# Semaphore bookkeeping for the row-transform image loads, and ordering of the Pool engine's result-store loop

A Trainium2 kernel in raw Bass, reviewed for correctness before it was run.

## The reference

~~~python
import numpy as np
import jax
import jax.numpy as jnp
def _softmax(x, axis=-1):
    return jax.nn.softmax(x, axis=axis)
def _gelu(x):
    return jax.nn.gelu(x, approximate=True)
def _silu(x):
    return jax.nn.silu(x)
def _sigmoid(x):
    return jax.nn.sigmoid(x)
def _layernorm(x, axis=-1, eps=1e-5):
    m = jnp.mean(x, axis=axis, keepdims=True)
    v = jnp.var(x, axis=axis, keepdims=True)
    return (x - m) / jnp.sqrt(v + eps)
def _scatter_add(tgt, idx, src, axis=0):
    return tgt.at[idx].add(src)
def _segment_sum(src, seg, n):
    return jax.ops.segment_sum(src, seg, n)
kernel_name = 'mk_conv_preact_d2_conv_nchw8_eee07d'
def setup_inputs(seed: int = 0):
    np.random.seed(seed)
    _w = jnp.asarray
    def _rec_inputs():
        import jax
        import jax.numpy as jnp
        _gk = jax.random.key(seed)
        x = 0.5003 + 0.5 * jax.random.normal(jax.random.fold_in(_gk, 1), (32, 8, 256, 256), jnp.float32)
        return x
    x = _rec_inputs()
    def _L0_conv_setup():
        import jax, jax.numpy as jnp
        import numpy as np
        N_BITS = 8
        HIDDEN = 32
        CTX = 9 * N_BITS - 1
        key = jax.random.key(seed)
        k_z, k_w1, k_b1, k_w2, k_b2 = jax.random.split(key, 5)
        B, k, H, W = (32, N_BITS, 256, 256)
        z = (jax.random.uniform(k_z, (B, k, H, W)) < 0.5).astype(jnp.float32)
        s1 = 1.0 / np.sqrt(CTX)
        s2 = 1.0 / np.sqrt(HIDDEN)
        W1 = jax.random.uniform(k_w1, (CTX, HIDDEN), minval=-s1, maxval=s1, dtype=jnp.float32)
        b1 = jax.random.uniform(k_b1, (HIDDEN,), minval=-s1, maxval=s1, dtype=jnp.float32)
        W2 = jax.random.uniform(k_w2, (HIDDEN, N_BITS), minval=-s2, maxval=s2, dtype=jnp.float32)
        b2 = jax.random.uniform(k_b2, (N_BITS,), minval=-s2, maxval=s2, dtype=jnp.float32)
        return {'z': z, 'W1': W1, 'b1': b1, 'W2': W2, 'b2': b2}
    _L0_conv_all = _L0_conv_setup()
    _L0_conv_in = {k: v for k, v in _L0_conv_all.items() if k in ('W1', 'b1', 'W2', 'b2', )}
    del _L0_conv_all
    def _L1_conv_setup():
        import jax, jax.numpy as jnp
        import numpy as np
        G = 4
        SC = 2
        WID = 10
        M1 = 12
        M2 = 12
        B = 8
        H = 256
        W = 256
        def _gconv1x1(x, w, b):
            Bb, _, Hh, Ww = x.shape
            xg = x.reshape(Bb, G, -1, Hh, Ww)
            y = jnp.einsum('bgihw,goi->bgohw', xg, w).reshape(Bb, -1, Hh, Ww)
            return y + b[None, :, None, None]
        def _gswish(x, beta):
            Bb, C, Hh, Ww = x.shape
            xg = x.reshape(Bb, G, -1, Hh, Ww)
            sp = jax.nn.softplus(beta)[None, :, None, None, None]
            return (xg * jax.nn.sigmoid(xg * sp) / 1.1).reshape(Bb, C, Hh, Ww)
        def _spectral_conv(x, w1, w2):
            Bb, _, Hh, Ww = x.shape
            Wf = Ww // 2 + 1
            xf = jnp.fft.rfft2(x).reshape(Bb, G, WID, Hh, Wf)
            w1c = w1[..., 0] + 1j * w1[..., 1]
            w2c = w2[..., 0] + 1j * w2[..., 1]
            lo = jnp.einsum('bgixy,gioxy->bgoxy', xf[:, :, :, :M1, :M2], w1c)
            hi = jnp.einsum('bgixy,gioxy->bgoxy', xf[:, :, :, Hh - M1:, :M2], w2c)
            out_ft = jnp.zeros((Bb, G, WID, Hh, Wf), jnp.complex64)
            out_ft = out_ft.at[:, :, :, :M1, :M2].set(lo)
            out_ft = out_ft.at[:, :, :, Hh - M1:, :M2].set(hi)
            return jnp.fft.irfft2(out_ft.reshape(Bb, G * WID, Hh, Wf), s=(Hh, Ww))
        key = jax.random.key(seed)
        ks = jax.random.split(key, 12)
        scale = 1.0 / (WID * WID)
        x = jax.random.normal(ks[0], (B, G * SC, H, W), jnp.float32)
        fc0_w = jax.random.normal(ks[1], (G, WID, SC + 2), jnp.float32) * 0.1
        fc0_b = jax.random.normal(ks[2], (G * WID,), jnp.float32) * 0.01
        w_w = jax.random.normal(ks[3], (4, G, WID, WID), jnp.float32) * 0.1
        w_b = jax.random.normal(ks[4], (4, G * WID), jnp.float32) * 0.01
        sp_w1 = scale * jax.random.uniform(ks[5], (4, G, WID, WID, M1, M2, 2), jnp.float32)
        sp_w2 = scale * jax.random.uniform(ks[6], (4, G, WID, WID, M1, M2, 2), jnp.float32)
        betas = jnp.full((4, G), 0.5, jnp.float32)
        fc1_w = jax.random.normal(ks[7], (G, 128, WID), jnp.float32) * 0.05
        fc1_b = jax.random.normal(ks[8], (G * 128,), jnp.float32) * 0.01
        fc2_w = jax.random.normal(ks[9], (G, SC, 128), jnp.float32) * 0.05
        fc2_b = jax.random.normal(ks[10], (G * SC,), jnp.float32) * 0.01
        return {'x': x, 'fc0_w': fc0_w, 'fc0_b': fc0_b, 'w_w': w_w, 'w_b': w_b, 'sp_w1': sp_w1, 'sp_w2': sp_w2, 'betas': betas, 'fc1_w': fc1_w, 'fc1_b': fc1_b, 'fc2_w': fc2_w, 'fc2_b': fc2_b}
    _L1_conv_all = _L1_conv_setup()
    _L1_conv_in = {k: v for k, v in _L1_conv_all.items() if k in ('fc0_w', 'fc0_b', 'w_w', 'w_b', 'sp_w1', 'sp_w2', 'betas', 'fc1_w', 'fc1_b', 'fc2_w', 'fc2_b', )}
    del _L1_conv_all
    return {
        "x": x,
        "L0_conv_W1": _L0_conv_in["W1"],
        "L0_conv_b1": _L0_conv_in["b1"],
        "L0_conv_W2": _L0_conv_in["W2"],
        "L0_conv_b2": _L0_conv_in["b2"],
        "L1_conv_fc0_w": _L1_conv_in["fc0_w"],
        "L1_conv_fc0_b": _L1_conv_in["fc0_b"],
        "L1_conv_w_w": _L1_conv_in["w_w"],
        "L1_conv_w_b": _L1_conv_in["w_b"],
        "L1_conv_sp_w1": _L1_conv_in["sp_w1"],
        "L1_conv_sp_w2": _L1_conv_in["sp_w2"],
        "L1_conv_betas": _L1_conv_in["betas"],
        "L1_conv_fc1_w": _L1_conv_in["fc1_w"],
        "L1_conv_fc1_b": _L1_conv_in["fc1_b"],
        "L1_conv_fc2_w": _L1_conv_in["fc2_w"],
        "L1_conv_fc2_b": _L1_conv_in["fc2_b"],
    }
def reference(x, L0_conv_W1, L0_conv_b1, L0_conv_W2, L0_conv_b2, L1_conv_fc0_w, L1_conv_fc0_b, L1_conv_w_w, L1_conv_w_b, L1_conv_sp_w1, L1_conv_sp_w2, L1_conv_betas, L1_conv_fc1_w, L1_conv_fc1_b, L1_conv_fc2_w, L1_conv_fc2_b):
    import jax
    import jax.numpy as jnp
    def _L0_conv_ref(z, W1, b1, W2, b2):
        import jax, jax.numpy as jnp
        import numpy as np
        N_BITS = 8
        HIDDEN = 32
        CTX = 9 * N_BITS - 1
        B, k, H, W = z.shape
        zp = jnp.pad(z, ((0, 0), (0, 0), (1, 1), (1, 1)))
        patches = jnp.stack([zp[:, :, di:di + H, dj:dj + W] for di in range(3) for dj in range(3)], axis=2)
        mask = jnp.ones((9,), z.dtype).at[4].set(0.0)
        patches = patches * mask[None, None, :, None, None]
        feat = patches.reshape(B, k * 9, H, W).transpose(0, 2, 3, 1)[..., :9 * k - 1]
        h = jax.nn.relu(jnp.einsum('bhwc,cd->bhwd', feat, W1) + b1)
        logits = jnp.einsum('bhwd,dn->bhwn', h, W2) + b2
        return logits.transpose(0, 3, 1, 2)
    def _L1_conv_ref(x, fc0_w, fc0_b, w_w, w_b, sp_w1, sp_w2, betas, fc1_w, fc1_b, fc2_w, fc2_b):
        import jax, jax.numpy as jnp
        import numpy as np
        G = 4
        SC = 2
        WID = 10
        M1 = 12
        M2 = 12
        B = 8
        H = 256
        W = 256
        def _gconv1x1(x, w, b):
            Bb, _, Hh, Ww = x.shape
            xg = x.reshape(Bb, G, -1, Hh, Ww)
            y = jnp.einsum('bgihw,goi->bgohw', xg, w).reshape(Bb, -1, Hh, Ww)
            return y + b[None, :, None, None]
        def _gswish(x, beta):
            Bb, C, Hh, Ww = x.shape
            xg = x.reshape(Bb, G, -1, Hh, Ww)
            sp = jax.nn.softplus(beta)[None, :, None, None, None]
            return (xg * jax.nn.sigmoid(xg * sp) / 1.1).reshape(Bb, C, Hh, Ww)
        def _spectral_conv(x, w1, w2):
            Bb, _, Hh, Ww = x.shape
            Wf = Ww // 2 + 1
            xf = jnp.fft.rfft2(x).reshape(Bb, G, WID, Hh, Wf)
            w1c = w1[..., 0] + 1j * w1[..., 1]
            w2c = w2[..., 0] + 1j * w2[..., 1]
            lo = jnp.einsum('bgixy,gioxy->bgoxy', xf[:, :, :, :M1, :M2], w1c)
            hi = jnp.einsum('bgixy,gioxy->bgoxy', xf[:, :, :, Hh - M1:, :M2], w2c)
            out_ft = jnp.zeros((Bb, G, WID, Hh, Wf), jnp.complex64)
            out_ft = out_ft.at[:, :, :, :M1, :M2].set(lo)
            out_ft = out_ft.at[:, :, :, Hh - M1:, :M2].set(hi)
            return jnp.fft.irfft2(out_ft.reshape(Bb, G * WID, Hh, Wf), s=(Hh, Ww))
        Bb, _, Hh, Ww = x.shape
        gridx = jnp.broadcast_to(jnp.linspace(0.0, 1.0, Hh)[:, None], (Hh, Ww))
        gridy = jnp.broadcast_to(jnp.linspace(0.0, 1.0, Ww)[None, :], (Hh, Ww))
        grid = jnp.stack([gridx, gridy], axis=0)
        xg = x.reshape(Bb, G, SC, Hh, Ww)
        gridb = jnp.broadcast_to(grid[None, None], (Bb, G, 2, Hh, Ww))
        h = jnp.concatenate([xg, gridb], axis=2).reshape(Bb, G * (SC + 2), Hh, Ww)
        h = _gconv1x1(h, fc0_w, fc0_b)
        for i in range(4):
            h1 = _spectral_conv(h, sp_w1[i], sp_w2[i])
            h2 = _gconv1x1(h, w_w[i], w_b[i])
            h = h1 + h2
            if i < 3:
                h = _gswish(h, betas[i])
        h = _gswish(_gconv1x1(h, fc1_w, fc1_b), betas[3])
        return _gconv1x1(h, fc2_w, fc2_b)
    def _gn(v, G=4, eps=1e-5):
        B_, C_, H_, W_ = v.shape
        g = v.reshape(B_, G, C_ // G, H_, W_)
        m = jnp.mean(g, axis=(2, 3, 4), keepdims=True)
        s = jnp.var(g, axis=(2, 3, 4), keepdims=True)
        return ((g - m) / jnp.sqrt(s + eps)).reshape(v.shape)
    def _ln_c(v, eps=1e-6):
        m = jnp.mean(v, axis=1, keepdims=True)
        s = jnp.var(v, axis=1, keepdims=True)
        return (v - m) / jnp.sqrt(s + eps)
    def _ln_t(v, eps=1e-5):
        m = jnp.mean(v, axis=-1, keepdims=True)
        s = jnp.var(v, axis=-1, keepdims=True)
        return (v - m) / jnp.sqrt(s + eps)
    def _to_tokens(v):
        B_, C_, H_, W_ = v.shape
        return v.reshape(B_, C_, H_ * W_).transpose(0, 2, 1)
    def _from_tokens(t, like):
        B_, C_, H_, W_ = like.shape
        return t.transpose(0, 2, 1).reshape(B_, C_, H_, W_)
    x = x + _L0_conv_ref(_gn(x), L0_conv_W1, L0_conv_b1, L0_conv_W2, L0_conv_b2)
    x = x + _L1_conv_ref(_gn(x), L1_conv_fc0_w, L1_conv_fc0_b, L1_conv_w_w, L1_conv_w_b, L1_conv_sp_w1, L1_conv_sp_w2, L1_conv_betas, L1_conv_fc1_w, L1_conv_fc1_b, L1_conv_fc2_w, L1_conv_fc2_b)
    return x
_drawn_inputs = setup_inputs
def setup_inputs(seed=0):
    import zlib
    import numpy as np
    out = dict(_drawn_inputs(seed))
    spreads = {'L1_conv_betas': (0.5, 0.6)}
    factors = {'L1_conv_fc0_w': 8.0,
     'L1_conv_fc0_b': 8.0,
     'L1_conv_w_w': 8.0,
     'L1_conv_w_b': 8.0,
     'L1_conv_sp_w1': 8.0,
     'L1_conv_sp_w2': 46.034,
     'L1_conv_fc1_w': 8.0,
     'L1_conv_fc1_b': 62.758,
     'L1_conv_fc2_w': 8.0,
     'L1_conv_fc2_b': 200.0}
    for name, (base, spread) in spreads.items():
        noise = np.random.default_rng([zlib.crc32(name.encode()), seed]).standard_normal(out[name].shape)
        drawn = base * np.exp(spread * noise) if base else spread * noise
        out[name] = jnp.asarray(drawn.astype(out[name].dtype))
    for name, factor in factors.items():
        out[name] = (out[name] * factor).astype(out[name].dtype)
    return out
~~~

## The kernel before

This version failed with a data race:

~~~text
RaceCondition: Single-core race (core 0)
WRITE(idle) without proper synchronization with prior op WRITE(idle) which is Pool instruction #11, but this WRITE is only synchronized with Pool instructions through #7.
Prior Instruction I-2724 :  PL TensorTensor wait:S[result_ready]>=R[Pool_tmp_2721] out=[dt.float32@idle_set:[[1, 128], [1, 1]]] in=[dt.float32@power_set:[[1, 128], [1, 1]], dt.float32@power_set:[[1, 128], [1, 1]]] op=AluOpType.add 
Current Instruction I-2724 :  PL TensorTensor wait:S[result_ready]>=R[Pool_tmp_2721] out=[dt.float32@idle_set:[[1, 128], [1, 1]]] in=[dt.float32@power_set:[[1, 128], [1, 1]], dt.float32@power_set:[[1, 128], [1, 1]]] op=AluOpType.add 
~~~

~~~python
from contextlib import ExitStack
import numpy as np
import concourse.bass as bass
from concourse import mybir
from concourse.alu_op_type import AluOpType as ALU
F32 = mybir.dt.float32
F32R = mybir.dt.float32r
ACT = mybir.ActivationFunctionType
AXIS = mybir.AxisListType
C, H, W = 8, 256, 256
HID = 32
G, SC, WID = 4, 2, 10
CH = G * WID
LAYERS = 4
KX, KY = 24, 12
FF = 128
PIX = H * W
ROW2 = 2 * W
PAD = W + 2
NBLK, BROWS, BSTEP = 3, 88, 84
PAIRS = BROWS // 2
BPIX = BROWS * W
CHUNKS = 8
XGRP = 11
FCH = 4
NFC = PAIRS // FCH
EPS = 1e-5
SHRINK = 1.1
def fourier_tables():
    kx = np.concatenate([np.arange(KX // 2), np.arange(-KX // 2, 0)])
    ky = np.arange(KY)
    row = 2 * np.pi / H * np.outer(np.arange(H), kx)
    col = 2 * np.pi / W * np.outer(np.arange(W), ky)
    fwd_row = np.concatenate([np.cos(row), -np.sin(row)], 1).reshape(2, 128, 2 * KX).transpose(1, 0, 2)
    c, s = np.cos(col), np.sin(col)
    from_re = np.concatenate([np.stack([c, s], -1).reshape(W, -1), np.stack([-s, c], -1).reshape(W, -1)], 1)
    from_im = np.concatenate([np.stack([s, -c], -1).reshape(W, -1), np.stack([c, s], -1).reshape(W, -1)], 1)
    fwd_col = np.stack([from_re, from_im], 1).reshape(2, 128, 2, 4 * KY).transpose(1, 0, 2, 3)
    inv_row = np.zeros((128, 2, H))
    for g in range(G):
        inv_row[32 * g:32 * g + KX, 0] = np.cos(row).T
        inv_row[32 * g:32 * g + KX, 1] = np.sin(row).T
    weight = np.where(ky == 0, 1.0, 2.0)[:, None] / (H * W)
    inv_col = np.zeros((32 * NBLK, W))
    for k in range(NBLK):
        inv_col[32 * k:32 * k + KY] = weight * c.T
        inv_col[32 * k + KY:32 * k + 2 * KY] = -weight * s.T
    f = lambda a: np.ascontiguousarray(a, np.float32)
    return f(fwd_row), f(fwd_col), f(inv_row), f(inv_col)
def grid_rows():
    gx = np.linspace(0.0, 1.0, H, dtype=np.float32)
    gy = np.linspace(0.0, 1.0, W, dtype=np.float32)
    rows = [np.repeat(gx[BSTEP * k:BSTEP * k + BROWS], W) for k in range(NBLK)]
    return np.stack([*rows, np.tile(gy, BROWS)]).astype(np.float32)
def group_mean():
    g = (np.arange(128) % C) // SC
    return np.where(g[:, None] == g[None], G / 128.0, 0.0).astype(np.float32)
def split_signs():
    s = np.zeros((3 * CH, 3), np.float32)
    s[CH:2 * CH, 0] = 1.0
    s[2 * CH:, 1] = -1.0
    s[:CH, 2] = -1.0
    s[CH:, 2] = 1.0
    return s
def program(nc, nb, x, conv1_w, conv1_b, conv2_w, conv2_b, lift_w, lift_b, mix_w, mix_b, spec_w, betas, fc1_w, fc1_b,
          fc2_w, fc2_b, fwd_row, fwd_col, inv_row, inv_col, grid, gmean, signs, out):
    with ExitStack() as ctx:
        def sb(name, shape, dt=F32):
            return ctx.enter_context(nc.sbuf_tensor(name, shape, dt))
        def sem(name):
            return ctx.enter_context(nc.semaphore(name))
        zpad = nc.dram_tensor("zpad", [C, H + 2, PAD], F32, kind="Internal")
        x1_d = nc.dram_tensor("x1_d", [C, H, W], F32, kind="Internal")
        x1n_d = nc.dram_tensor("x1n_d", [C, H, W], F32, kind="Internal")
        h_d = nc.dram_tensor("h_d", [CH, H, W], F32, kind="Internal")
        hmem = sb("hmem", [128, BPIX])
        h = hmem[0:NBLK * CH, :]
        xt = hmem[:, 0:4096]
        x1t = hmem[:, 4096:8192]
        zt = hmem[:, 8192:12288]
        col = [hmem[:, 12288 + 4096 * n:16384 + 4096 * n] for n in range(2)]
        hid = [hmem[:, 20480 + 512 * n:20992 + 512 * n] for n in range(2)]
        arena = sb("arena", [128, 6144])
        xc = arena[0:28, 0:XGRP * ROW2]
        himg = [arena[:, 2560 * n:2560 * n + 2560] for n in range(2)]
        prod = arena[:, 0:2400]
        s1 = sb("s1", [128, 2 * 2 * WID * 128])
        s1v = s1[:, :].rearrange("p (h r c m) -> p h r c m", h=2, r=2, c=WID)
        z3 = [arena[0:3 * CH, 2048 * n:2048 * n + 2048] for n in range(3)]
        fsb = arena[:, 2400:2880].rearrange("p (c f) -> p c f", c=WID)
        act = [s1[:, 1024 * n:1024 * n + 1024] for n in range(2)]
        high = s1[0:3 * CH, 2048:3072]
        xr = s1[0:96, 3072:3584]
        ob = s1[0:96, 3584:4096]
        split = [sb(f"split{n}", [3 * CH, 1024], F32R) for n in range(2)]
        gst = sb("gst", [32 * NBLK, BROWS * NBLK * CH])
        gstv = gst[:, :].rearrange("p (y c) -> p y c", c=NBLK * CH)
        wspec = sb("wspec", [128, WID * WID * 2 * KY])
        c1w = sb("c1w", [128, 64]); c1b = sb("c1b", [128, 1]); c2w = sb("c2w", [128, 32]); c2b = sb("c2b", [128, 1])
        liftw = sb("liftw", [28, NBLK * CH]); hb = sb("hb", [NBLK * CH, 1 + LAYERS])
        mixw = sb("mixw", [NBLK * CH, LAYERS, NBLK * CH])
        mixl = sb("mixl", [NBLK * CH, NBLK * CH])
        layb = sb("layb", [NBLK * CH, 2])
        power = sb("power", [128, 1])
        idle = sb("idle", [128, 1])
        beta = sb("beta", [128, 12]); sp = sb("sp", [128, 12]); spt = sb("spt", [128, 12]); rsp = sb("rsp", [128, 12])
        fscale = sb("fscale", [128, LAYERS])
        f1w = sb("f1w", [3 * CH, G * FF], F32R); f1b = sb("f1b", [128, G])
        f2w = sb("f2w", [128, G, FCH, 32]); f2b = sb("f2b", [128, 1])
        fwdr = sb("fwdr", [128, 2, 2 * KX]); fwdc = sb("fwdc", [128, 2, 2, 4 * KY])
        invr = sb("invr", [128, 2, H]); invc = sb("invc", [32 * NBLK, W])
        gm = sb("gm", [128, 128]); sg = sb("sg", [3 * CH, 3])
        stats = sb("stats", [128, CHUNKS, 6]); mv = sb("mv", [128, 8])
        ot = sb("ot", [128, 2, 12, 32])
        PS = ctx.enter_context(nc.psum_tensor("PS", [128, 8, 512], F32))
        gnps = PS[:, 7, :]
        s_w = sem("weights_loaded"); s_set = sem("setup_vector"); s_sact = sem("setup_scalar")
        s_zero = sem("border_zeroed")
        s_x = sem("x_loaded"); s_stin = sem("stats_in"); s_stps = sem("stats_summed"); s_var = sem("variance")
        s_rstd = sem("rstd"); s_z = sem("z_ready"); s_zst = sem("z_stored")
        s_col = [sem("col0_loaded"), sem("col1_loaded")]
        s_mm1 = sem("conv1_done"); s_relu = sem("relu_done"); s_mm2 = sem("conv2_done"); s_x1 = sem("x1_chunk")
        s_x1st = sem("x1_stored"); s_xc = sem("lift_input")
        s_row = sem("rows_summed"); s_hrow = sem("rows_ready"); s_hst = sem("h_stored")
        s_himg = [sem("image0_loaded"), sem("image1_loaded")]; s_wsp = sem("spectral_weights")
        s_st1 = sem("row_transform"); s_s1ev = sem("row_transform_kept"); s_st2 = sem("column_transform")
        s_ot = sem("modes_mixed"); s_g = sem("inverse_rows"); s_gA = sem("inverse_rows_kept_scalar")
        s_gD = sem("inverse_rows_kept_vector")
        s_T = [sem(f"z3_{k}_loaded") for k in range(3)]
        s_tm = sem("operand_split"); s_fc1 = sem("fc1_done"); s_silu = sem("silu_done"); s_fc2 = sem("fc2_done")
        s_xr = sem("residual_loaded"); s_fo = sem("result_ready"); s_out = sem("result_stored")
        HEAD, HEAD_MM1, HEAD_ST1, HEAD_TM = 8, 4, 1, 6
        OUT_PER = NFC * NBLK * 16
        consts = [(c1w[:, :], conv1_w), (c1b[:, :], conv1_b), (c2w[:, :], conv2_w), (c2b[:, :], conv2_b),
                  (liftw[:, :], lift_w), (hb[:, 0:1], lift_b), (hb[:, 1:1 + LAYERS], mix_b), (mixw[:, :, :], mix_w),
                  (beta[:, :], betas), (arena[0:3 * CH, 0:G * FF], fc1_w), (f1b[:, :], fc1_b), (f2w[:, :, :, :], fc2_w),
                  (f2b[:, :], fc2_b), (fwdr[:, :, :], fwd_row), (fwdc[:, :, :, :], fwd_col), (invr[:, :, :], inv_row),
                  (invc[:, :], inv_col), (gm[:, :], gmean), (sg[:, :], signs)]
        raw1 = arena[0:3 * CH, 0:G * FF]
        half1 = arena[0:3 * CH, G * FF:2 * G * FF]
        SETUP_V = 4
        def inverse_parts(n):
            parts = []
            for slot in (n, n + 2):
                for k in range(NBLK):
                    y = BSTEP * k
                    src = PS[32 * slot:32 * slot + 2 * KY, 0:4, :].rearrange("p g (s y) -> p g s y", s=2)
                    dst = gstv[32 * k:32 * k + 2 * KY, :, CH * k:CH * k + CH].rearrange("p y (g o) -> p g o y", g=G)
                    parts.append((dst[:, :, slot:slot + 5:4, :], src[:, :, :, y:y + BROWS]))
                    if slot < 2:
                        parts.append((dst[:, :, 8 + slot, :], PS[32 * slot:32 * slot + 2 * KY, 4:8, y:y + BROWS]))
            return parts
        GP = [len(inverse_parts(n)) for n in range(2)]
        block = ctx.enter_context(nc.Block())
        def pieces(dram, img, m):
            return [bass.AP(dram, img + half * 128 * W + m * ROW2, [[PIX, C], [16 * W, CHUNKS], [1, ROW2]])
                    for half in range(2)]
        @block.sync
        def _(sp_):
            for dst, src in consts:
                sp_.dma_start(dst, src).then_inc(s_w, 16)
            sp_.wait_ge(s_set, 1)
            sp_.dma_start(bass.AP(zpad, 0, [[5547, 96], [1, 5547]]), gst[:, 0:5547]).then_inc(s_zero, 16)
            sp_.wait_ge(s_zero, 16)
            with sp_.Fori(0, nb) as i:
                sp_.wait_ge(s_out, i * OUT_PER)
                for m in range(8):
                    for half, src in enumerate(pieces(x, i * (C * PIX), m)):
                        p = 16 * m + 8 * half
                        sp_.dma_start(xt[p:p + 8, :].rearrange("p (a b) -> p a b", a=CHUNKS), src).then_inc(s_x, 16)
                sp_.wait_ge(s_z, i * 2 + 1)
                for m in range(8):
                    for half in range(2):
                        p = 16 * m + 8 * half
                        for r in range(2):
                            y = 128 * half + 2 * m + r
                            dst = bass.AP(zpad, (y + 1) * PAD + 1, [[(H + 2) * PAD, C], [16 * PAD, CHUNKS], [1, W]])
                            src = zt[p:p + 8, :].rearrange("p (a b) -> p a b", a=CHUNKS)[:, :, r * W:r * W + W]
                            sp_.dma_start(dst, src).then_inc(s_zst, 16)
                sp_.wait_ge(s_zst, (i + 1) * 512)
                with sp_.Fori(0, CHUNKS // 2) as j:
                    for par in range(2):
                        sp_.wait_ge(s_mm1, i * 32 + (j * 2 + par) * 4)
                        for half in range(2):
                            for dy in range(3):
                                for dx in (0, 2) if dy == 1 else (0, 1, 2):
                                    tap = 3 * dy + dx - (3 * dy + dx > 4)
                                    p = 64 * half + tap * C
                                    at = (j * 2 + par) * (16 * PAD) + (128 * half + dy) * PAD + dx
                                    sp_.dma_start(
                                        col[par][p:p + 8, :].rearrange("p (a b) -> p a b", b=W),
                                        bass.AP(zpad, at, [[(H + 2) * PAD, C], [PAD, 16], [1, W]]),
                                    ).then_inc(s_col[par], 16)
                sp_.wait_ge(s_x1, i * 8 + 8)
                for m in range(8):
                    for half, dst in enumerate(pieces(x1_d, 0, m)):
                        p = 16 * m + 8 * half
                        sp_.dma_start(dst, x1t[p:p + 8, :].rearrange("p (a b) -> p a b", a=CHUNKS)).then_inc(s_x1st, 16)
                sp_.wait_ge(s_z, i * 2 + 2)
                for m in range(8):
                    for half, dst in enumerate(pieces(x1n_d, 0, m)):
                        p = 16 * m + 8 * half
                        sp_.dma_start(dst, zt[p:p + 8, :].rearrange("p (a b) -> p a b", a=CHUNKS)).then_inc(s_x1st, 16)
                sp_.wait_ge(s_x1st, (i + 1) * 512)
                with sp_.Fori(0, PAIRS // XGRP) as j:
                    sp_.wait_ge(s_row, i * 220 + j * XGRP)
                    for k in range(NBLK):
                        sp_.dma_start(xc[8 * k:8 * k + 8, :],
                                      bass.AP(x1n_d, j * (XGRP * ROW2) + k * BSTEP * W, [[PIX, C], [1, XGRP * ROW2]])
                                      ).then_inc(s_xc, 16)
                    sp_.dma_start(xc[24:28, :], grid[:, bass.ds(j * (XGRP * ROW2), XGRP * ROW2)]).then_inc(s_xc, 16)
                with sp_.Fori(0, LAYERS) as l:
                    sp_.wait_ge(s_ot, i * 4 + l)
                    sp_.dma_start(wspec[:, :], spec_w[bass.ds(l, 1), :, :].rearrange("a p n -> (a p) n")).then_inc(s_wsp, 16)
                    for q in range(PAIRS // XGRP):
                        sp_.wait_ge(s_hrow, i * 220 + l * 44 + XGRP * (q + 1))
                        for k in range(NBLK):
                            y0 = 2 * XGRP * q
                            n = min(2 * XGRP, (BSTEP if k < NBLK - 1 else BROWS) - y0)
                            sp_.dma_start(bass.AP(h_d, (BSTEP * k + y0) * W, [[PIX, CH], [1, n * W]]),
                                          hmem[CH * k:CH * k + CH, y0 * W:(y0 + n) * W]).then_inc(s_hst, 16)
                    sp_.wait_ge(s_hst, (i * 4 + l + 1) * 192)
                    for c in range(8):
                        sp_.wait_ge(s_st1, (i * 4 + l) * 8 + c)
                        for t in range(2):
                            sp_.dma_start(himg[c % 2].rearrange("p (t c x) -> p t c x", t=2, c=5)[:, t],
                                          bass.AP(h_d, 5 * c * PIX + t * 128 * W, [[W, 128], [PIX, 5], [1, W]])
                                          ).then_inc(s_himg[c % 2], 16)
                sp_.wait_ge(s_hrow, i * 220 + 220)
                with sp_.Fori(0, NFC) as c:
                    for k in range(NBLK):
                        sp_.wait_ge(s_tm, i * 66 + c * 6 + (2 * k + 2))
                        for r in range(3):
                            sp_.dma_start(z3[k][CH * r:CH * r + CH, :],
                                          hmem[CH * k:CH * k + CH, bass.ds(c * (FCH * ROW2), FCH * ROW2)]
                                          ).then_inc(s_T[k], 16)
            sp_.wait_ge(s_out, nb * OUT_PER)
        @block.tensor
        def _(pe):
            pe.wait_ge(s_w, 16 * len(consts))
            pe.wait_ge(s_set, SETUP_V)
            pe.sem_inc(s_fc1, HEAD)
            pe.sem_inc(s_mm1, HEAD_MM1)
            pe.sem_inc(s_st1, HEAD_ST1)
            with pe.Fori(0, nb) as i:
                def group_sums(n):
                    for r in range(2):
                        pe.wait_ge(s_stin, i * 4 + 2 * n + r + 1)
                        nc.tensor.matmul(gnps[:, r:r + 1], gm[:, :], mv[:, 3 * r:3 * r + 1],
                                         start=True, stop=True).then_inc(s_stps, 1)
                group_sums(0)
                with pe.Fori(0, CHUNKS // 2) as j:
                    for par in range(2):
                        chunk = i * 8 + j * 2 + par
                        pe.wait_ge(s_col[par], (i * 4 + j + 1) * 256)
                        def second(q):
                            pe.wait_ge(s_relu, chunk * 4 + q + 1)
                            if q == 0:
                                pe.wait_ge(s_x1, chunk)
                            mm = nc.tensor.matmul(PS[32 * q:32 * q + 32, 2, :], c2w[:, :], hid[q % 2],
                                                  start=True, stop=True, tile_position=(0, 32 * q))
                            if q == 3:
                                mm.then_inc(s_mm2, 1)
                        for q in range(4):
                            for u in range(2):
                                mm = nc.tensor.matmul(PS[64 * u:64 * u + 64, q % 2, :], c1w[:, :],
                                                      col[par][:, (2 * q + u) * ROW2:(2 * q + u + 1) * ROW2],
                                                      start=True, stop=True, tile_position=(0, 64 * u))
                            mm.then_inc(s_mm1, 1)
                            if q:
                                second(q - 1)
                        second(3)
                group_sums(1)
                with pe.Fori(0, PAIRS // XGRP) as j:
                    pe.wait_ge(s_xc, (i * 4 + j + 1) * 64)
                    for p in range(XGRP):
                        pe.wait_ge(s_hrow, i * 220 + j * XGRP + max(p - 3, 0))
                        mm = nc.tensor.matmul(PS[0:NBLK * CH, p % 4, :], liftw[:, :], xc[:, p * ROW2:(p + 1) * ROW2],
                                              start=True, stop=True).then_inc(s_row, 1)
                with pe.Fori(0, LAYERS) as l:
                    lay = i * 4 + l
                    for c in range(8):
                        pe.wait_ge(s_himg[c % 2], lay * 128 + (c // 2 + 1) * 32)
                        if c >= 2:
                            pe.wait_ge(s_s1ev, lay * 16 + 2 * (c - 1))
                        im = himg[c % 2].rearrange("p (t c x) -> p t c x", t=2, c=5)
                        for ch in range(5):
                            for xh in range(2):
                                at = (xh * 5 + ch) * 48
                                for t in range(2):
                                    mm = nc.tensor.matmul(PS[:, 4 + c % 2, at:at + 48], im[:, t, ch, 128 * xh:128 * xh + 128],
                                                          fwdr[:, t, :], start=t == 0, stop=t == 1)
                        mm.then_inc(s_st1, 1)
                    pe.wait_ge(s_s1ev, lay * 16 + 16)
                    for ch in range(WID):
                        n = 0
                        for xh in range(2):
                            for r in range(2):
                                mm = nc.tensor.matmul(PS[:, 6, ch * 48:ch * 48 + 48], s1v[:, xh, r, ch, :],
                                                      fwdc[:, xh, r, :], start=n == 0, stop=n == 3)
                                n += 1
                    mm.then_inc(s_st2, 1)
                    pe.wait_ge(s_ot, lay + 1)
                    for g in range(G):
                        for s in (2, 0, 1):
                            bank, at = (4 + g, 0) if s == 2 else (g, 256 * s)
                            for cs in range(2):
                                mm = nc.tensor.matmul(PS[:, bank, at:at + 256],
                                                      ot[32 * g:32 * g + 32, cs, 4 * s:4 * s + 4, :].rearrange("p a b -> p (a b)"),
                                                      invr[32 * g:32 * g + 32, cs, :], start=cs == 0, stop=cs == 1,
                                                      tile_position=(32 * g, 0))
                    mm.then_inc(s_g, 1)
                    pe.wait_ge(s_gA, lay * GP[0] + GP[0])
                    pe.wait_ge(s_gD, lay * GP[1] + GP[1])
                    for p in range(PAIRS):
                        if p >= 4:
                            pe.wait_ge(s_hrow, i * 220 + l * 44 + 44 + p - 3)
                        nc.tensor.matmul(PS[0:NBLK * CH, p % 4, :], mixl[:, :], h[:, p * ROW2:(p + 1) * ROW2],
                                         start=True, stop=True)
                        for r in range(2):
                            mm = nc.tensor.matmul(PS[0:NBLK * CH, p % 4, r * W:r * W + W], gstv[:, 2 * p + r, :], invc[:, :],
                                                  start=False, stop=True, skip_group_check=True)
                        mm.then_inc(s_row, 1)
                with pe.Fori(0, NFC) as c:
                    step = HEAD + (i * NFC + c) * 24
                    def fc2(s):
                        u, g = divmod(s, G)
                        k, half = divmod(u, 2)
                        pe.wait_ge(s_silu, (i * NFC + c) * 24 + s + 1)
                        if s == 0:
                            pe.wait_ge(s_fo, i * NFC + c)
                        for p in range(2):
                            mm = nc.tensor.matmul(PS[32 * k:32 * k + 32, 6, :], f2w[:, g, 2 * half + p, :],
                                                  act[s % 2][:, p * 512:p * 512 + 512],
                                                  start=g == 0 and half == 0 and p == 0, stop=g == 3 and half == 1 and p == 1,
                                                  tile_position=(0, 32 * k))
                        if s == 23:
                            mm.then_inc(s_fc2, 1)
                    for s in range(24):
                        u, g = divmod(s, G)
                        if g == 0:
                            pe.wait_ge(s_tm, i * 66 + c * 6 + (u + 1 + HEAD_TM))
                        for p in range(2):
                            mm = nc.tensor.matmul(PS[:, 2 * (s % 3) + p, :], f1w[:, g * FF:g * FF + FF],
                                                  split[u % 2][:, p * 512:p * 512 + 512], start=True, stop=True)
                        mm.then_inc(s_fc1, 1)
                        if s:
                            fc2(s - 1)
                    fc2(23)
        @block.scalar
        def _(act_):
            act_.wait_ge(s_w, 16 * len(consts))
            act_.wait_ge(s_set, 2)
            nc.scalar.activation(rsp[:, :], spt[:, :], ACT.Exp).then_inc(s_sact, 1)
            act_.wait_ge(s_set, 3)
            nc.scalar.activation(spt[:, :], sp[:, :], ACT.Ln).then_inc(s_sact, 1)
            act_.wait_ge(s_set, SETUP_V)
            def rows(lead, pass_, bias, scale, func, group=PAIRS):
                for p in range(PAIRS):
                    act_.wait_ge(s_row, lead + pass_ * 44 + p + 1)
                    bank = (p % group) % 4
                    nc.scalar.activation(h[:, p * ROW2:(p + 1) * ROW2], PS[0:NBLK * CH, bank, :], func,
                                         bias=bias, scale=scale).then_inc(s_hrow, 1)
            def transforms(lay):
                for c in range(8):
                    act_.wait_ge(s_st1, lay * 8 + (c + 1 + HEAD_ST1))
                    if c == 0:
                        act_.wait_ge(s_st2, lay)
                    o = 5 * (c % 2)
                    for xh in range(2):
                        src = PS[:, 4 + c % 2, xh * 240:xh * 240 + 240].rearrange("p (c r k) -> p c r k", c=5, r=2)
                        for r in range(2):
                            e = nc.scalar.activation(s1v[:, xh, r, o:o + 5, 32 * (c // 2):32 * (c // 2) + KX],
                                                     src[:, :, r, :], ACT.Identity)
                            if r:
                                e.then_inc(s_s1ev, 1)
                act_.wait_ge(s_g, lay + 1)
                for e in inverse_parts(0):
                    nc.scalar.activation(*e, ACT.Identity).then_inc(s_gA, 1)
            with act_.Fori(0, nb) as i:
                with act_.Fori(0, CHUNKS // 2) as j:
                    for n in range(8):
                        act_.wait_ge(s_mm1, i * 32 + j * 8 + (n + 1 + HEAD_MM1))
                        nc.scalar.activation(hid[n % 2], PS[:, n % 2, :], ACT.Relu, bias=c1b[:, 0:1]).then_inc(s_relu, 1)
                rows(i * 220, 0, hb[:, 0:1], 1.0, ACT.Identity, XGRP)
                with act_.Fori(0, LAYERS - 1) as l:
                    transforms(i * 4 + l)
                    rows(i * 220, l + 1, layb[:, 0:1], layb[:, 1:2], ACT.Silu)
                transforms(i * 4 + (LAYERS - 1))
                rows(i * 220, LAYERS, hb[:, LAYERS:LAYERS + 1], 1.0, ACT.Identity)
                with act_.Fori(0, NFC) as c:
                    for s in range(24):
                        g = s % G
                        act_.wait_ge(s_fc1, i * (24 * NFC) + c * 24 + (s + 1 + HEAD))
                        pair = 2 * (s % 3)
                        nc.scalar.activation(act[s % 2], PS[:, pair:pair + 2, :].rearrange("p a b -> p (a b)"), ACT.Silu,
                                             bias=f1b[:, g:g + 1], scale=sp[:, 8 + g:9 + g]).then_inc(s_silu, 1)
        @block.vector
        def _(dve):
            V = nc.vector
            dve.sem_inc(s_tm, HEAD_TM)
            V.memset(gst[:, :], 0.0)
            V.memset(s1[:, :], 0.0)
            V.memset(ot[:, :, :, :], 0.0)
            V.memset(power[:, :], -0.5)
            V.drain().then_inc(s_set, 1)
            dve.wait_ge(s_w, 16 * len(consts))
            V.tensor_scalar(sp[:, :], beta[:, :], -1.0, None, ALU.mult)
            V.drain()
            V.tensor_tensor(spt[:, :], beta[:, :], sp[:, :], ALU.min)
            V.drain().then_inc(s_set, 1)
            dve.wait_ge(s_sact, 1)
            V.tensor_scalar(sp[:, :], rsp[:, :], 1.0, None, ALU.add)
            V.drain().then_inc(s_set, 1)
            dve.wait_ge(s_sact, 2)
            V.tensor_scalar(sp[:, :], beta[:, :], 0.0, None, ALU.max)
            V.drain()
            V.tensor_tensor(sp[:, :], sp[:, :], spt[:, :], ALU.add)
            V.drain()
            V.tensor_scalar(sp[:, :], sp[:, :], 1e-20, SHRINK, ALU.max, ALU.mult)
            V.drain()
            V.reciprocal(rsp[:, :], sp[:, :])
            V.tensor_scalar(sp[:, :], sp[:, :], 1.0 / SHRINK, None, ALU.mult)
            V.drain()
            V.memset(fscale[:, 0:1], 1.0)
            V.tensor_copy(fscale[:, 1:LAYERS], rsp[:, 4:7])
            for l in range(LAYERS - 1):
                V.tensor_scalar(hb[:, l + 1:l + 2], hb[:, l + 1:l + 2], sp[0:NBLK * CH, l:l + 1], None, ALU.mult)
                V.tensor_scalar(mixw[:, l + 1, :], mixw[:, l + 1, :], rsp[0:NBLK * CH, l:l + 1], None, ALU.mult)
            for g in range(G):
                V.tensor_scalar(f1b[:, g:g + 1], f1b[:, g:g + 1], sp[:, 8 + g:9 + g], None, ALU.mult)
                V.tensor_scalar(f2w[:, g].rearrange("p a b -> p (a b)"), f2w[:, g].rearrange("p a b -> p (a b)"),
                                rsp[:, 8 + g:9 + g], None, ALU.mult)
            V.tensor_copy(half1.bitcast(F32R), raw1)
            V.drain()
            V.tensor_scalar(raw1, raw1, sg[:, 1:2], None, ALU.mult)
            V.drain()
            V.scalar_tensor_tensor(f1w[:, :], half1, sg[:, 2:3], raw1, ALU.mult, ALU.add)
            V.drain().then_inc(s_set, SETUP_V - 3)
            def normalise(t, n, i):
                V.bn_aggr(mv[:, 0:2], stats[:, :, :].rearrange("p a b -> p (a b)"))
                V.drain().then_inc(s_stin, 1)
                dve.wait_ge(s_stps, i * 4 + 2 * n + 1)
                V.tensor_copy(mv[:, 2:3], gnps[:, 0:1])
                V.drain()
                V.tensor_tensor(mv[:, 4:5], mv[:, 0:1], mv[:, 2:3], ALU.subtract)
                V.drain()
                V.tensor_tensor(mv[:, 5:6], mv[:, 4:5], mv[:, 4:5], ALU.mult)
                V.drain()
                V.tensor_tensor(mv[:, 3:4], mv[:, 5:6], mv[:, 1:2], ALU.add)
                V.drain().then_inc(s_stin, 1)
                dve.wait_ge(s_stps, i * 4 + 2 * n + 2)
                V.tensor_scalar(mv[:, 6:7], gnps[:, 1:2], EPS, None, ALU.add).then_inc(s_var, 1)
                dve.wait_ge(s_rstd, i * 2 + n + 1)
                V.tensor_scalar(zt, t, mv[:, 2:3], mv[:, 7:8], ALU.subtract, ALU.mult).then_inc(s_z, 1)
            def operand(i, c, k):
                dve.wait_ge(s_T[k], i * (NFC * 48) + c * 48 + 48)
                for half in range(2):
                    u = 2 * k + half
                    z = z3[k][:, half * 1024:half * 1024 + 1024]
                    dve.wait_ge(s_fc1, i * (24 * NFC) + c * 24 + (4 * u - 4 + HEAD))
                    V.tensor_copy(high.bitcast(F32R), z)
                    V.drain()
                    V.scalar_tensor_tensor(split[half][:, :], z, sg[:, 0:1], high, ALU.mult, ALU.subtract)
                    V.drain().then_inc(s_tm, 1)
            with dve.Fori(0, nb) as i:
                dve.wait_ge(s_x, i * 256 + 256)
                for c in range(CHUNKS):
                    V.bn_stats(stats[:, c, :], xt[:, c * 512:c * 512 + 512])
                V.drain()
                normalise(xt, 0, i)
                with dve.Fori(0, CHUNKS) as c:
                    dve.wait_ge(s_mm2, i * 8 + c + 1)
                    V.scalar_tensor_tensor(x1t[:, bass.ds(c * 512, 512)], PS[:, 2, :], c2b[:, 0:1],
                                           xt[:, bass.ds(c * 512, 512)], ALU.add, ALU.add)
                    V.drain().then_inc(s_x1, 1)
                dve.wait_ge(s_zst, i * 512 + 512)
                for c in range(CHUNKS):
                    V.bn_stats(stats[:, c, :], x1t[:, c * 512:c * 512 + 512])
                V.drain()
                normalise(x1t, 1, i)
                with dve.Fori(0, LAYERS) as l:
                    lay = i * 4 + l
                    dve.wait_ge(s_st2, lay + 1)
                    V.tensor_copy(mixl[:, :], mixw[:, bass.ds(l, 1), :].rearrange("p a b -> p (a b)"))
                    V.tensor_copy(layb[:, 0:1], hb[:, bass.ds(l + 1, 1)])
                    V.tensor_copy(layb[:, 1:2], sp[0:NBLK * CH, bass.ds(l, 1)])
                    V.tensor_scalar(fsb.rearrange("p a b -> p (a b)"), PS[:, 6, 0:480], fscale[:, bass.ds(l, 1)], None, ALU.mult)
                    V.drain()
                    dve.wait_ge(s_wsp, lay * 16 + 16)
                    for r in range(2):
                        f = fsb[:, :, 24 * r:24 * r + 24].unsqueeze(2).to_broadcast([128, WID, WID, 24])
                        V.tensor_tensor(prod.rearrange("p (i o f) -> p i o f", i=WID, o=WID),
                                        wspec[:, :].rearrange("p (i o f) -> p i o f", i=WID, o=WID), f, ALU.mult)
                        V.drain()
                        V.tensor_reduce(ot[:, 0, 0:WID, KY * r:KY * r + KY],
                                        prod.rearrange("p (i o k r) -> p o k i r", i=WID, o=WID, r=2), AXIS.XY, ALU.add)
                        V.drain()
                    V.tensor_scalar(ot[:, 1, 0:WID, 0:KY], ot[:, 0, 0:WID, KY:2 * KY], -1.0, None, ALU.mult)
                    V.tensor_copy(ot[:, 1, 0:WID, KY:2 * KY], ot[:, 0, 0:WID, 0:KY])
                    V.drain().then_inc(s_ot, 1)
                    dve.wait_ge(s_g, lay + 1)
                    for dst, src in inverse_parts(1):
                        V.tensor_copy(dst, src).then_inc(s_gD, 1)
                with dve.Fori(0, NFC) as c:
                    for k in range(NBLK):
                        operand(i, c, k)
                    dve.wait_ge(s_fc2, i * NFC + c + 1)
                    dve.wait_ge(s_xr, i * (NFC * 48) + c * 48 + 48)
                    dve.wait_ge(s_out, i * OUT_PER + c * 48)
                    V.scalar_tensor_tensor(ob, PS[0:96, 6, :], f2b[0:96, 0:1], xr, ALU.add, ALU.add).then_inc(s_fo, 1)
        @block.gpsimd
        def _(pool):
            with pool.Fori(0, nb) as i:
                for n in range(2):
                    pool.wait_ge(s_var, i * 2 + n + 1)
                    nc.gpsimd.tensor_tensor(mv[:, 7:8], mv[:, 6:7], power[:, :], ALU.pow).then_inc(s_rstd, 1)
                pool.wait_ge(s_hrow, i * 220 + 220)
                with pool.Fori(0, NFC) as c:
                    for k in range(NBLK):
                        pool.dma_start(xr[32 * k:32 * k + 32, :],
                                       bass.AP(x1_d, c * (FCH * ROW2) + k * BSTEP * W, [[ROW2, FCH], [PIX, C], [1, ROW2]])
                                       ).then_inc(s_xr, 16)
                    pool.wait_ge(s_fo, i * NFC + c + 1)
                    nc.gpsimd.tensor_tensor(idle[:, :], power[:, :], power[:, :], ALU.add)
                    for k in range(NBLK):
                        pool.dma_start(bass.AP(out, i * (C * PIX) + c * (FCH * ROW2) + k * BSTEP * W,
                                               [[ROW2, FCH], [PIX, C], [1, ROW2]]), ob[32 * k:32 * k + 32, :]
                                       ).then_inc(s_out, 16)
            pool.wait_ge(s_out, nb * OUT_PER)
def layouts(x, L0_conv_W1, L0_conv_b1, L0_conv_W2, L0_conv_b2, L1_conv_fc0_w, L1_conv_fc0_b, L1_conv_w_w, L1_conv_w_b,
            L1_conv_sp_w1, L1_conv_sp_w2, L1_conv_betas, L1_conv_fc1_w, L1_conv_fc1_b, L1_conv_fc2_w, L1_conv_fc2_b):
    w1, w2, b1, b2 = (np.asarray(a) for a in (L0_conv_W1, L0_conv_W2, L0_conv_b1, L0_conv_b2))
    conv1_w = np.zeros((2, 8, C, 2, HID), np.float32)
    for tap in range(9):
        if tap != 4:
            for c in range(C):
                if c * 9 + tap < 9 * C - 1:
                    for half in range(2):
                        conv1_w[half, tap - (tap > 4), c, half] = w1[c * 9 + tap]
    conv2_w = np.zeros((4, HID, 4, C), np.float32)
    for n in range(4):
        conv2_w[n, :, n] = w2
    fc0, ww = np.asarray(L1_conv_fc0_w), np.asarray(L1_conv_w_w)
    lift_w = np.zeros((28, NBLK, G, WID), np.float32)
    mix_w = np.zeros((NBLK, G, WID, LAYERS, NBLK, G, WID), np.float32)
    for k in range(NBLK):
        for g in range(G):
            for n in range(SC):
                lift_w[C * k + SC * g + n, k, g] = fc0[g, :, n]
            lift_w[C * NBLK + k, k, g] = fc0[g, :, SC]
            lift_w[C * NBLK + NBLK, k, g] = fc0[g, :, SC + 1]
            mix_w[k, g, :, :, k, g, :] = ww[:, g].transpose(2, 0, 1)
    spec = np.concatenate([np.asarray(L1_conv_sp_w1), np.asarray(L1_conv_sp_w2)], 4)
    spec_w = np.zeros((LAYERS, G, 32, WID * WID * 2 * KY), np.float32)
    spec_w[:, :, :KX] = spec.transpose(0, 1, 4, 2, 3, 5, 6).reshape(LAYERS, G, KX, -1)
    be = np.asarray(L1_conv_betas)
    betas = np.zeros((128, 12), np.float32)
    betas[:NBLK * CH, 0:4] = np.tile(np.repeat(be, WID, axis=1), (1, NBLK)).T
    betas[:, 4:8] = np.repeat(be, 32, axis=1).T
    betas[:, 8:12] = be[3][None]
    f1, f2 = np.asarray(L1_conv_fc1_w), np.asarray(L1_conv_fc2_w)
    fc1_w = np.zeros((3, G, WID, G, FF), np.float32)
    fc2_w = np.zeros((FF, G, FCH, FCH, G, SC), np.float32)
    for g in range(G):
        fc1_w[:, g, :, g, :] = f1[g].T[None]
        for n in range(FCH):
            fc2_w[:, g, n, n, g, :] = f2[g].T
    fwd_row, fwd_col, inv_row, inv_col = fourier_tables()
    return {
        "x": np.asarray(x), "conv1_w": conv1_w.reshape(128, 64), "conv1_b": np.tile(b1, 4)[:, None],
        "conv2_w": conv2_w.reshape(128, 32), "conv2_b": np.tile(b2, 16)[:, None],
        "lift_w": lift_w.reshape(28, NBLK * CH), "lift_b": np.tile(np.asarray(L1_conv_fc0_b), NBLK)[:, None],
        "mix_w": mix_w.reshape(NBLK * CH, LAYERS, NBLK * CH), "mix_b": np.tile(np.asarray(L1_conv_w_b), (1, NBLK)).T,
        "spec_w": spec_w.reshape(LAYERS, 128, -1), "betas": betas, "fc1_w": fc1_w.reshape(3 * CH, G * FF),
        "fc1_b": np.asarray(L1_conv_fc1_b).reshape(G, FF).T, "fc2_w": fc2_w.reshape(FF, G, FCH, 32),
        "fc2_b": np.tile(np.asarray(L1_conv_fc2_b), 16)[:, None], "fwd_row": fwd_row, "fwd_col": fwd_col,
        "inv_row": inv_row, "inv_col": inv_col, "grid": grid_rows(), "gmean": group_mean(), "signs": split_signs(),
    }
def kernel(**inputs):
    import concourse.bacc as bacc
    from concourse.bass_utils import run_bass_kernel_spmd
    arrays = {f"in_{k}": np.ascontiguousarray(v) for k, v in layouts(**inputs).items()}
    nc = bacc.Bacc("TRN2", target_bir_lowering=False, num_devices=1)
    args = {k[3:]: nc.dram_tensor(k, a.shape, mybir.dt.from_np(a.dtype), kind="ExternalInput")
            for k, a in arrays.items()}
    nb = arrays["in_x"].shape[0]
    out = nc.dram_tensor("out_x", arrays["in_x"].shape, F32, kind="ExternalOutput")
    ins = {k: v if k in ("x",) else v.ap() for k, v in args.items()}
    program(nc, nb, out=out, **ins)
    r = run_bass_kernel_spmd(nc, [arrays], core_ids=[0])
    return r.results[0]["out_x"]
~~~

## The change

The change orders the Pool engine's repeated write of `idle` by draining the engine before the result stores are issued. It also removes the artificial head start on `s_st1`, so that this semaphore counts finished row-transform chunks only. The image loads wait only where a `himg` buffer is reused inside a layer. The first two loads of a layer rely on the ordering that the stored rows already give.

~~~diff
--- before.py
+++ after.py
@@ -128,9 +128,9 @@
         s_gD = sem("inverse_rows_kept_vector")
         s_T = [sem(f"z3_{k}_loaded") for k in range(3)]
         s_tm = sem("operand_split"); s_fc1 = sem("fc1_done"); s_silu = sem("silu_done"); s_fc2 = sem("fc2_done")
         s_xr = sem("residual_loaded"); s_fo = sem("result_ready"); s_out = sem("result_stored")
-        HEAD, HEAD_MM1, HEAD_ST1, HEAD_TM = 8, 4, 1, 6
+        HEAD, HEAD_MM1, HEAD_TM = 8, 4, 6
         OUT_PER = NFC * NBLK * 16
         consts = [(c1w[:, :], conv1_w), (c1b[:, :], conv1_b), (c2w[:, :], conv2_w), (c2b[:, :], conv2_b),
                   (liftw[:, :], lift_w), (hb[:, 0:1], lift_b), (hb[:, 1:1 + LAYERS], mix_b), (mixw[:, :, :], mix_w),
                   (beta[:, :], betas), (arena[0:3 * CH, 0:G * FF], fc1_w), (f1b[:, :], fc1_b), (f2w[:, :, :, :], fc2_w),
@@ -220,9 +220,10 @@
                             sp_.dma_start(bass.AP(h_d, (BSTEP * k + y0) * W, [[PIX, CH], [1, n * W]]),
                                           hmem[CH * k:CH * k + CH, y0 * W:(y0 + n) * W]).then_inc(s_hst, 16)
                     sp_.wait_ge(s_hst, (i * 4 + l + 1) * 192)
                     for c in range(8):
-                        sp_.wait_ge(s_st1, (i * 4 + l) * 8 + c)
+                        if c >= 2:
+                            sp_.wait_ge(s_st1, (i * 4 + l) * 8 + (c - 1))
                         for t in range(2):
                             sp_.dma_start(himg[c % 2].rearrange("p (t c x) -> p t c x", t=2, c=5)[:, t],
                                           bass.AP(h_d, 5 * c * PIX + t * 128 * W, [[W, 128], [PIX, 5], [1, W]])
                                           ).then_inc(s_himg[c % 2], 16)
@@ -240,9 +241,8 @@
             pe.wait_ge(s_w, 16 * len(consts))
             pe.wait_ge(s_set, SETUP_V)
             pe.sem_inc(s_fc1, HEAD)
             pe.sem_inc(s_mm1, HEAD_MM1)
-            pe.sem_inc(s_st1, HEAD_ST1)
             with pe.Fori(0, nb) as i:
                 def group_sums(n):
                     for r in range(2):
                         pe.wait_ge(s_stin, i * 4 + 2 * n + r + 1)
@@ -362,9 +362,9 @@
                     nc.scalar.activation(h[:, p * ROW2:(p + 1) * ROW2], PS[0:NBLK * CH, bank, :], func,
                                          bias=bias, scale=scale).then_inc(s_hrow, 1)
             def transforms(lay):
                 for c in range(8):
-                    act_.wait_ge(s_st1, lay * 8 + (c + 1 + HEAD_ST1))
+                    act_.wait_ge(s_st1, lay * 8 + (c + 1))
                     if c == 0:
                         act_.wait_ge(s_st2, lay)
                     o = 5 * (c % 2)
                     for xh in range(2):
@@ -522,8 +522,9 @@
                                        bass.AP(x1_d, c * (FCH * ROW2) + k * BSTEP * W, [[ROW2, FCH], [PIX, C], [1, ROW2]])
                                        ).then_inc(s_xr, 16)
                     pool.wait_ge(s_fo, i * NFC + c + 1)
                     nc.gpsimd.tensor_tensor(idle[:, :], power[:, :], power[:, :], ALU.add)
+                    pool.drain()
                     for k in range(NBLK):
                         pool.dma_start(bass.AP(out, i * (C * PIX) + c * (FCH * ROW2) + k * BSTEP * W,
                                                [[ROW2, FCH], [PIX, C], [1, ROW2]]), ob[32 * k:32 * k + 32, :]
                                        ).then_inc(s_out, 16)
~~~

## The check

The check is the build for the chip, then a run in the instruction-level simulator with its race detector on. The run must end, and the outputs must be finite and agree with the reference within bounds. The ways it can end:

A. it passes
B. a data race: two accesses to the same memory (SBUF, PSUM or DRAM) that nothing orders, a PSUM bank conflict among them
C. a semaphore race: a wait that different increments can meet, or an increment or clear that is not ordered with a wait and can change what the wait sees
D. deadlock or hang: instructions wait on each other for ever, whether the build finds the cycle, the simulator stops, or the run times out
E. NaN or inf turns up in an output or on the way
F. wrong values: finite, but they differ from the reference by more than the check allows
G. a read of memory that was never written or still holds another tile's data, or an access out of bounds
H. the build refuses the kernel: no space, an operand or instruction that the hardware rules do not allow, or a check of the builder such as low-precision accumulation
I. the chip stops the program with an error

## The review, before the run

**Pool loop and `idle`.** The old failure was an unordered write-after-write by Pool on `idle`, one chunk after the other. `pool.drain()` now stands between that write and everything Pool does later, including the next trip and the next image. The vector code uses the same idiom (`V.tensor_scalar(sp...)`, `V.drain()`, then a dependent op), and the earlier run went past those places without a report. `power` is written once, in setup. The drain waits only for Pool's own work, so it adds no cycle.

**`s_st1` counts.** PE adds 8 per layer and nothing else now adds to it. ACT waits `lay * 8 + (c + 1)`, which is exactly chunk c. SP waits `(i * 4 + l) * 8 + (c - 1)` for c >= 2. That is chunk c-2 finished, the last user of `himg[c % 2]`, and it equals the old threshold less the head of 1. All uses of `HEAD_ST1` are gone.

**Least trusted place: loads c = 0 and c = 1, which now have no `s_st1` wait.** They overwrite images 6 and 7 of the previous layer.
- SP first waits `s_hst` for 192 per layer, and those stores wait for all 44 `s_hrow` of pass l.
- For l >= 1, ACT produces those rows after `transforms(lay-1)`, whose last wait is `s_st1 >= lay*8`. PE has then read both buffers. For l = 0 of a later image, ACT's program order gives the same.
- `xc` in the same arena is closed by `s_row` then `s_hrow`. `prod` and `fsb` are closed by `sp_.wait_ge(s_ot, i * 4 + l)`. `z3` of the previous image is closed by `s_out`.
- `s_himg` gains 4 × 32 = 128 per parity and layer. PE waits `lay * 128 + (c // 2 + 1) * 32`, and no later pair is issued before PE has passed the earlier wait.

**Final loop, trips the old run did not reach.**
- `s_tm` adds 6 per chunk with head 6. SP's wait means the previous chunk's two halves of block k are done.
- `s_fc1` has head 8, so operand u waits for 4u-4 finished steps, the end of u-2, and `split` is free.
- fc1 bank pairs repeat every 3 steps. `fc2(s-2)` has waited for Silu s-2 before step s is issued.
- Bank 6 is held until `s_fo`. `ob` is held by `dve.wait_ge(s_out, i * OUT_PER + c * 48)`. `xr` is reloaded only after `s_fo`.
- Output blocks overlap: block 0 at c = 10 writes rows 80–87, and block 1 at c = 0 wrote 84–91. The `s_out` wait orders the two, and both hold the same values.

**Next image.** `s_out >= i * 528` guards `hmem`, and transitively `z3`, `x1_d`, `s1` and the PSUM banks. Padding modes in `s1` hold stale `act`/`high`/`xr`/`ob` data from image 1 on. The data is finite and `spec_w` is zero on partitions 24–31 of each group, so the product is zero.

**PSUM.** The inverse evacuation gives ACT slots 0 and 2 and DVE slots 1 and 3. These are different quadrants, so the rule in the Trainium skill's page "PSUM — Partial Sum Buffer" against two engines in one bank and quadrant is kept. Row tiles g write different banks. `start=False` follows a `start=True` over the whole 512 columns.

**Values.** The Fourier signs, the doubled weight for ky > 0, the SiLU rescaling through `rsp`, the three-term float32r split and the channel layouts all agree with the reference. Group variance is var + (m-M)², averaged over 32 partitions.

**Space.** The SBUF tensors sum to about 210.9 kB per partition, below 208 KiB.

**Left open.** `s_col` reaches 32 × 1024 = 32768 in the last image, and no page seen states a limit for a semaphore. The run is also long: 32 images.

Chances: A 0.80, B 0.05, C 0.03, D 0.04, E 0.01, F 0.04, G 0.01, H 0.01, I 0.01.

Forecast: A.

## The result

The version passed the check.

## Why

**The write of `idle`.** The earlier run failed because two executions of one Pool instruction wrote `idle` with nothing ordering them: the report prints the same `I-2724` as prior and as current. Its only wait is on `result_ready`, that is `pool.wait_ge(s_fo, i * NFC + c + 1)`. Vector raises that semaphore, and it does not depend on Pool's own add having finished. Now `pool.drain()` follows the add, so each write is complete before Pool issues the stores or starts another trip. Nothing reads `idle`, so the old fault was one of ordering and could not have changed a value. A drain placed outside the chunk loop would have left the trips of one image unordered, as before (not run).

**Counts on `s_st1`.** PE adds one for each of the 8 chunks of a layer. With `pe.sem_inc(s_st1, HEAD_ST1)` gone, ACT's `act_.wait_ge(s_st1, lay * 8 + (c + 1))` means exactly that chunk c is finished.

SP's old threshold `(i * 4 + l) * 8 + c` included the head of 1. The new `(i * 4 + l) * 8 + (c - 1)` therefore asks for the same work: chunk c-2 is finished, the last reader of `himg[c % 2]`.

PE and ACT had to change together. SP, left at its old threshold, would have waited for one chunk more, without a deadlock. These slips were not run:
- Had ACT kept `+ HEAD_ST1`, it would have needed 9 at c = 7 of layer 0. PE, after 8 chunks, stands at `pe.wait_ge(s_s1ev, lay * 16 + 16)`, which needs ACT's chunk 7. The two would wait for ever.
- Had PE kept the head while ACT lost it, ACT could have read PSUM one chunk too early.

**Loads c = 0 and c = 1.** These no longer wait on `s_st1`, and they overwrite the images of chunks 6 and 7 of the layer before. The order comes by a longer way:
- SP waits `sp_.wait_ge(s_hst, (i * 4 + l + 1) * 192)`.
- Those 12 stores wait on `s_hrow` up to `i * 220 + l * 44 + 44`.
- For l >= 1, ACT writes those rows after `transforms` of the layer before, whose last wait on `s_st1` is for `lay * 8`.
- For l = 0 of a later image, the lift rows come after the previous image's `transforms(i * 4 + (LAYERS - 1))` in ACT's own order.

The other users of the same bytes in `arena` are closed too. `prod` and `fsb` are closed by `sp_.wait_ge(s_ot, i * 4 + l)`, `xc` through `s_row` and `s_hrow`, and `z3` by `sp_.wait_ge(s_out, i * OUT_PER)`. A bound of `c >= 3` in place of `c >= 2` would have let the load of chunk 2 overwrite image 0 under PE's matmuls (not run).

**The rest of the chunk loop.** The earlier run reached the Pool add at least twice, so the parts before it in the first image had already run without a report, with the old `s_st1` counts. `s_tm`, `s_fc1`, `ob` and `xr` are unchanged, and they hold by the waits the review counts.

**Not settled.** Both edits came together, and no run has only one of them. The printed error names `idle` alone, so no run shows that the head on `s_st1` was itself a fault. The drain is the only edit on the Pool engine, and the report names only a Pool instruction.

## On a chip

Silu and Ln are read from piecewise-cubic tables with a finite error, as the Trainium skill's page "ScalarE: Activation LUTs" states; nothing shown says how closely the simulator follows those tables. By the code, `s_col` reaches 32 × 1024 = 32768 with 32 images, and nothing shown states the largest value a semaphore can hold on the chip.

## The review in hindsight

The forecast was right. The deciding step was the one on the loads with c = 0 and c = 1. The review did not stop at the missing wait. It followed SP's `s_hst` to the stores, the stores to `s_hrow`, and the rows to ACT's last wait on `s_st1` at `lay*8`, and it handled l = 0 of a later image separately.

It also compared the old and new thresholds with the head taken out, which shows that for c >= 2 nothing was loosened. For `idle` it placed the drain between the write and the next trip, which answers the printed report.

The SBUF total of about 210.9 kB against about 208 KiB is right when the tensors are added up. The semaphore value of 32768 was correctly left open, and the pass does not settle it for a chip. One wording is loose: the last wait in `transforms` is on `s_g`, and the wait at `lay*8` is its last on `s_st1`. The conclusion holds all the same.

## What to carry to other kernels

When a semaphore's head start is removed, rewrite the increment and every wait as "work finished", and compare old and new thresholds for each waiter. When a wait is dropped as redundant, name the whole chain that replaces it, and check it separately for the first trip, a later trip and the first trip of the next outer loop. In a loop, also ask what orders an instruction against its own previous execution: a wait on another engine's semaphore need not do it. The Trainium skill's page "GPSIMD Engine Reference" states that consecutive Pool instructions are not a barrier between the cores.
